# A change to a kernel

A Trainium2 kernel in raw Bass. Each change is traced through the code before it is run; then its result is given, and at the end why.

## The inputs

From the reference program:

~~~python
kernel_name = 'mk_gnn_resnorm_d2_gnn_r32_51dab5'
~~~

The reference program's inputs, by name, type and shape:

~~~text
x: float32 [96, 1024]
src: int32 [3072]
dst: int32 [3072]
edge_type_5: int32 [3072]
edge_type_8: int32 [3072]
L0_gnn_edge_type_weights: float32 [4]
L0_gnn_wq: float32 [1024, 1024]
L0_gnn_bq: float32 [1024]
L0_gnn_wk: float32 [1024, 1024]
L0_gnn_bk: float32 [1024]
L0_gnn_wv: float32 [1024, 1024]
L0_gnn_bv: float32 [1024]
L0_gnn_wiq: float32 [1024, 1024]
L0_gnn_biq: float32 [1024]
L0_gnn_wik: float32 [1024, 1024]
L0_gnn_bik: float32 [1024]
L0_gnn_wiv: float32 [1024, 1024]
L0_gnn_biv: float32 [1024]
L0_gnn_wo: float32 [1024, 1024]
L0_gnn_bo: float32 [1024]
L1_gnn_weight: float32 [8, 1024, 1024]
L1_gnn_root: float32 [1024, 1024]
L1_gnn_bias: float32 [1024]
L1_gnn_w_gate: float32 [2048, 1024]
L1_gnn_b_gate: float32 [1024]
~~~

## The kernel

This version passes the check below. Parts that the changes do not touch are left out, as marked.

~~~python
from contextlib import ExitStack
import concourse.bass as bass
from concourse import mybir
NODES = 96
EDGES = 3072
FEATURES = 1024
HEADS = 16
HEAD_DIM = FEATURES // HEADS
RELATIONS = 8
CLASSES = 4
P = 128
# ... lines 12 to 17 stand in the diff
MATRICES = 18
RAW_SLOTS = 2 * QUARTERS
SPLIT_SLOTS = 4
PLAIN = (0, 4)
MIXED = 7
EDGE_CHUNKS = EDGES // P
SPAN = CHUNKS * NODES
K, Q, K2, Q2, V, V2, OUT, ROOT, REL0 = range(9)
GATE_X, GATE_U = MATRICES - 2, MATRICES - 1
HEADS_PER_GROUP = 4
# ... lines 28 to 41 left out
def gnn_block(nc, weights, xT, x, edge_rows, edge_pair, type_weights, bias_T, bias_rows, out):
# ... lines 43 to 46 left out
    GROUP = HEADS_PER_GROUP * NODES
    with ExitStack() as ctx:
        def sb(name, shape, dt):
            return ctx.enter_context(nc.sbuf_tensor(name, shape, dt))
        def sem(name):
            return ctx.enter_context(nc.semaphore(name))
        raw = sb("raw", [P, RAW_SLOTS, QUARTER], f32)
        high = sb("high", [P, SPLIT_SLOTS, FEATURES], f32r)
        low = sb("low", [P, SPLIT_SLOTS, FEATURES], f32r)
        full_op = [sb(f"full_op{s}", [P, SPAN], f32) for s in range(3)]
# ... lines 57 to 61 left out
        src_hot = area[:, 8832:9984].bitcast(bf16)
# ... lines 63 to 68 left out
        means = area[:, 0:RELATIONS * SPAN]
        tanh_u = area[0:NODES, 6144:7168]
        tanh_less_x = area[0:NODES, 7168:8192]
        twice_x1 = area[0:NODES, 8192:9216]
        adj = area[0:NODES, 9216:9984]
        natural = sb("natural", [NODES, FEATURES], f32)
        resid = sb("resid", [NODES, FEATURES], f32)
        x1 = sb("x1", [NODES, FEATURES], f32)
# ... lines 77 to 92 left out
        index = sb("index", [P, CLASSES * NODES], i16)
# ... lines 94 to 96 left out
        edge_c = sb("edge_c", [P, 4, EDGE_CHUNKS], f32)
# ... lines 98 to 112 left out
        bias_of = sb("bias_of", [NODES, NODES], f32)
        degree = sb("degree", [NODES, RELATIONS], f32)
        degree_inv = sb("degree_inv", [NODES, RELATIONS], f32)
        mask = sb("mask", [NODES, NODES], f32)
# ... lines 117 to 126 stand in the diff
        TR = 4
        U = 4
        X1_T = 2
        SCORE_BANKS = [6, 2, 3, 7]
        PV_BANKS = [4, 5, 2, 3]
# ... lines 132 to 138 stand in the diff
        split_free = sem("split_free")
        high_ready = sem("high_ready")
        low_ready = sem("low_ready")
        full_ready = sem("full_ready")
# ... lines 143 to 151 left out
        first_in = sem("first_in")
        v_natural = sem("v_natural")
        v_transposed, v_full, v_high = sem("v_transposed"), sem("v_full"), sem("v_high")
        attn_full, attn_high = sem("attn_full"), sem("attn_high")
        opened_ready = sem("opened_ready")
        rows_clear = sem("rows_clear")
# ... lines 158 to 163 stand in the diff
        kind_a, kind_e, kind_l = sem("kind_a"), sem("kind_e"), sem("kind_l")
        scores_ready = sem("scores_ready")
        max_ready = sem("max_ready")
# ... lines 167 to 173 left out
        degree_ready, diag_ready, inverse_ready = sem("degree_ready"), sem("diag_ready"), sem("inverse_ready")
        adj_ready, adj_high_ready, adj_low_ready = sem("adj_ready"), sem("adj_high_ready"), sem("adj_low_ready")
        resid_ready = sem("resid_ready")
# ... lines 177 to 189 stand in the diff
        def used(matrix):
            return SPLIT_SLOTS + splits_before(matrix + 1)
        def split_chunks(matrix):
            todo = [c for c in range(CHUNKS) if c not in plain_chunks(matrix)]
            return [(n, c, matrix % 2 * QUARTERS + c // CHUNKS_PER_QUARTER, c % CHUNKS_PER_QUARTER * FEATURES,
                     (splits_before(matrix) + n) % SPLIT_SLOTS) for n, c in enumerate(todo)]
        block = ctx.enter_context(nc.Block())
        @block.sync
        def _(sp):
            sp.dma_start(full_op[X_OP][:, :], xT).then_inc(xT_in, 16)
            sp.dma_start(raw[:, 0, 0:FEATURES], weights[0, :, 0:FEATURES]).then_inc(first_in, 16)
            sp.dma_start(raw[:, 0, FEATURES:QUARTER], weights[0, :, FEATURES:QUARTER]).then_inc(raw_in[0], 16)
            for slot in range(1, RAW_SLOTS):
                sp.dma_start(raw[:, slot, :], weights[slot, :, :]).then_inc(raw_in[slot], 16)
                if slot == 2:
                    sp.dma_start(biases[:, :, :], bias_T).then_inc(biases_in, 16)
            sp.dma_start(resid[:, :], x).then_inc(x_in, 16)
            sp.wait_ge(rows_clear, 1)
            for r in range(3):
                sp.dma_start(rows[32 * r:32 * r + 1, :], bias_rows[r:r + 1, :]).then_inc(rows_in, 16)
            def load_pair(before, trip, step):
                for slot in range(RAW_SLOTS):
                    parity, quarter = divmod(slot, QUARTERS)
                    matrix, last = before + parity, quarter * CHUNKS_PER_QUARTER + CHUNKS_PER_QUARTER - 1
                    made = splits_before(matrix) + sum(c not in plain_chunks(matrix) for c in range(last + 1))
                    if any(c // CHUNKS_PER_QUARTER == quarter for c in plain_chunks(matrix)):
                        sp.wait_ge(split_free, trip * step + (SPLIT_SLOTS + made))
                    else:
                        sp.wait_ge(low_ready, trip * step + made)
                    src = weights[(before + 2) * QUARTERS + slot:, :, :][bass.ds(trip * RAW_SLOTS, 1), :, :]
                    sp.dma_start(raw[:, slot, :], src.rearrange("a p n -> (a p) n")).then_inc(raw_in[slot], 16)
            with sp.Fori(0, 3) as trip:
                load_pair(K, trip, 2 * splits(K))
# ... lines 223 to 231 stand in the diff
            nc.gpsimd.memset(ident[:, :], 0.0).then_inc(split_free, SPLIT_SLOTS)
            nc.gpsimd.memset(not_later[:, :, :], BIG_KEY).then_inc(consts, 1)
            pool.wait_ge(consts, 1)
# ... lines 235 to 255 left out
        def _(act):
# ... lines 257 to 260 left out
            def split_high(matrix, ns, trip=None):
                for n, chunk, slot, at, ring in [x for x in split_chunks(matrix) if x[0] in ns]:
                    loads, taken = arrivals(matrix), splits_before(matrix) + n + 1
                    if trip is not None:
                        loads, taken = trip * 16 + loads, trip * (2 * CHUNKS) + taken
                    act.wait_ge(raw_in[slot], loads)
                    act.wait_ge(split_free, taken)
                    nc.scalar.copy(high[:, ring, :], raw[:, slot, at:at + FEATURES]).then_inc(high_ready, 1)
            def copy_natural(matrix, bank, before):
                act.wait_ge(split_free, used(matrix))
                if before:
                    act.wait_ge(transposed, before)
                nc.scalar.copy(natural[:, :].rearrange("n (b f) -> n b f", b=HALVES),
                               psum[0:NODES, bank:bank + 2, :]).then_inc(natural_ready, 1)
# ... lines 275 to 287 left out
            nc.scalar.activation(kind_exp[:, :], kind_abs[:, :], ACT.Exp, scale=-1.0).then_inc(kind_e, 1)
            act.wait_ge(kind_e, 1)
            act.wait_ge(consts, CONST_ALL)
            nc.scalar.activation(kind_log[:, :], kind_exp[:, :], ACT.Ln,
                                 bias=ones[0:NODES, 0:1]).then_inc(kind_l, 1)
# ... lines 293 to 300 left out
            def exponentials(group):
                act.wait_ge(max_ready, group + 1)
                for h in range(group * HEADS_PER_GROUP, (group + 1) * HEADS_PER_GROUP):
                    cols = slice(h * NODES, (h + 1) * NODES)
                    last = nc.scalar.activation(probs[:, cols], probs[:, cols], ACT.Exp,
                                                bias=neg_max[:, h:h + 1], accum_out=exp_sum[:, h:h + 1])
                last.then_inc(exp_ready, 1)
            def copy_probs_T(group):
                act.wait_ge(probs_T_ready, group + 1)
                nc.scalar.copy(probs_T[:, group * GROUP:(group + 1) * GROUP],
                               psum[0:NODES, SCORE_BANKS[group], 0:GROUP]).then_inc(probs_T_copied, 1)
            def high_half(s, half, full, made):
                cols = slice(half * GROUP, (half + 1) * GROUP)
                act.wait_ge(full, half + 1)
                nc.scalar.copy(high_op[s][:, cols], full_op[s][:, cols]).then_inc(made, 1)
# ... lines 316 to 319 left out
            nc.scalar.copy(rows_high, rows[:, :]).then_inc(rows_high_ready, 1)
# ... lines 321 to 325 left out
            for half, cols in enumerate(HALF_COLS):
                nc.scalar.copy(natural[:, cols], psum[0:NODES, half, :]).then_inc(v_natural, 1)
            exponentials(1)
            high_half(X_OP, 0, v_full, v_high)
            high_half(X_OP, 1, v_full, v_high)
# ... lines 331 to 337 stand in the diff
            split_high(V2, range(5, 6))
            split_high(OUT, range(1))
            copy_probs_T(2)
            act.wait_ge(split_free, used(V2))
            nc.scalar.copy(v2.rearrange("n (b f) -> n b f", b=HALVES),
                           psum[0:NODES, 0:2, :]).then_inc(v2_ready, 1)
            copy_probs_T(3)
# ... lines 345 to 351 stand in the diff
            act.wait_ge(opened_ready, 3)
            for half, cols in enumerate(HALF_COLS):
                act.wait_ge(x1_ready, half + 1)
                nc.scalar.copy(x1_high[:, cols], x1[:, cols]).then_inc(x1_high_ready, 1)
            high_from_psum(X_OP, 0, 5)
            high_from_psum(X_OP, 1, 6)
            split_high(ROOT, range(3, 5))
# ... lines 359 to 374 stand in the diff
                split_high(REL0, range(1, CHUNKS), trip)
                split_high(REL0 + 1, range(1), trip)
                mean_operand(1, trip * 2 + 1, trip * (2 * CHUNKS) + used(REL0 - 1))
                split_high(REL0 + 1, range(1, CHUNKS), trip)
            split_high(GATE_X, range(3))
            act.wait_ge(v_transposed, HALVES)
# ... lines 381 to 385 left out
            split_high(GATE_X, range(7, CHUNKS))
            split_high(GATE_U, range(2))
            nc.scalar.preload_act_table(ACT.Tanh)
            split_high(GATE_U, range(2, CHUNKS))
            nc.scalar.activation(tanh_u.rearrange("n (b f) -> n b f", b=HALVES), psum[0:NODES, U:U + 2, :],
                                 ACT.Tanh).then_inc(tanh_ready, 1)
# ... lines 392 to 397 stand in the diff
            def step(instruction):
                steps[0] += 1
                instruction.then_inc(dve_step, 1)
            def split_low(matrix, ns, trip=None):
                for n, chunk, slot, at, ring in [x for x in split_chunks(matrix) if x[0] in ns]:
                    made = splits_before(matrix) + n + 1
                    if trip is not None:
                        made = trip * (2 * CHUNKS) + made
                    dve.wait_ge(high_ready, made)
                    nc.vector.tensor_tensor(low[:, ring, :], raw[:, slot, at:at + FEATURES],
                                            high[:, ring, :].bitcast(f32), ALU.subtract).then_inc(low_ready, 1)
            def low_operand(s, n):
                dve.wait_ge(high_op_ready, n)
                nc.vector.tensor_tensor(low_op[s][:, :], full_op[s][:, :], high_op[s][:, :].bitcast(f32),
                                        ALU.subtract).then_inc(op_ready[s], 1)
            def low_from_psum(s, half, n):
                cols = slice(half * GROUP, (half + 1) * GROUP)
                dve.wait_ge(high_op_ready, n)
                nc.vector.tensor_tensor(low_op[s][:, cols], psum[:, X1_T + half, 0:GROUP],
                                        high_op[s][:, cols].bitcast(f32), ALU.subtract).then_inc(op_ready[s], 1)
            def biased_operand(s, n):
                dve.wait_ge(transposed, n + 1)
                nc.vector.tensor_tensor(
# ... lines 421 to 423 left out
                    .broadcast_to([P, 2, CHUNKS // 2, NODES]), ALU.add).then_inc(full_ready, 1)
# ... lines 425 to 429 left out
            nc.vector.scalar_tensor_tensor(kind_abs[:, :], kind[:, :], -1.0, kind[:, :],
                                           ALU.mult, ALU.max).then_inc(kind_a, 1)
# ... lines 432 to 440 left out
            dve.wait_ge(dve_step, steps[0])
            step(nc.vector.scalar_tensor_tensor(tmp_b[:, :], type5_c, CLASSES - 1.0, tmp_a[:, :], ALU.add, ALU.add))
            step(nc.vector.tensor_scalar(count_w[:, :], count_at[:, :], PACK - 1.0, 1.0, ALU.mult, ALU.add))
            dve.wait_ge(dve_step, steps[0])
            step(nc.vector.tensor_tensor(digit[:, :], tmp_b[:, :], powers[:, :].bitcast(bf16), ALU.mult))
            step(nc.vector.scalar_tensor_tensor(tmp_a[:, :], count_at[:, :], -4.0, type8_c, ALU.mult, ALU.add))
            dve.wait_ge(dve_step, steps[0])
            step(nc.vector.scalar_tensor_tensor(count_at[:, :], tmp_a[:, :], float(NODES), dst_c, ALU.mult, ALU.add))
            def nearest_later(banks):
                for n in banks:
                    dve.wait_ge(keys_ready, n + 1)
# ... lines 452 to 458 stand in the diff
            dve.wait_ge(kind_l, 1)
            step(nc.vector.scalar_tensor_tensor(kind_bias[:, :], kind[:, :], 0.0, kind_log[:, :], ALU.max, ALU.add))
            nearest_later(range(3, 6))
            dve.wait_ge(keys_used, EDGE_CHUNKS // 4)
            dve.wait_ge(dve_step, steps[0])
            step(nc.vector.scalar_tensor_tensor(mask_w[:, :], nearest[:, :], 0.0, digit[:, :], ALU.is_gt, ALU.mult))
            dve.wait_ge(dve_step, steps[0])
# ... lines 466 to 477 stand in the diff
            def count_hots(first, count):
                with dve.Fori(0, count // HOT_STEP) as i:
                    for chunk in (i * HOT_STEP + (first + n) for n in range(HOT_STEP)):
                        nc.vector.tensor_scalar(count_hot[:, bass.ds(chunk * GROUP, GROUP)], index[:, :],
# ... lines 482 to 493 stand in the diff
            split_low(K2, range(2, 4))
# ... lines 495 to 511 stand in the diff
            dve.wait_ge(history_read, 1)
            step(nc.vector.tensor_scalar(mask[:, :], history[:, :], 0.0, NO_EDGE, ALU.is_equal, ALU.mult))
            step(nc.vector.tensor_scalar(last_kind[:, :], history[:, :].bitcast(i32), KIND_BITS, None,
                                         ALU.bitwise_and))
            dve.wait_ge(dve_step, steps[0])
            for k in range(CLASSES):
                step(nc.vector.tensor_scalar(by_kind[:, k, :], last_kind[:, :], float(k << KIND_SHIFT),
                                             kind_bias[:, k:k + 1], ALU.is_equal, ALU.mult))
            dve.wait_ge(dve_step, steps[0])
            step(nc.vector.tensor_reduce(bias_of[:, :], by_kind[:, :, :].rearrange("s k d -> s d k"),
                                         axis=AX.X, op=ALU.add))
            dve.wait_ge(dve_step, steps[0])
# ... lines 524 to 528 left out
            def masked_scores(group):
                dve.wait_ge(scores_ready, group + 1)
                dve.wait_ge(dve_step, steps[0])
# ... lines 532 to 536 left out
                dve.wait_ge(dve_step, steps[0])
                nc.vector.tensor_reduce(group_cols(neg_max, group), head_view(group), axis=AX.X, op=ALU.max,
                                        negate=True).then_inc(max_ready, 1)
            def normalise(group):
                dve.wait_ge(exp_ready, group + 1)
                step(nc.vector.reciprocal(group_cols(exp_inv, group), group_cols(exp_sum, group)))
                dve.wait_ge(dve_step, steps[0])
                nc.vector.tensor_tensor(
                    head_view(group), head_view(group),
                    group_cols(exp_inv, group).unsqueeze(2).broadcast_to([NODES, HEADS_PER_GROUP, NODES]),
                    ALU.mult).then_inc(probs_ready, 1)
            def low_half(s, half, made):
                cols = slice(half * GROUP, (half + 1) * GROUP)
                dve.wait_ge(made, half + 1)
                nc.vector.tensor_tensor(low_op[s][:, cols], full_op[s][:, cols],
                                        high_op[s][:, cols].bitcast(f32), ALU.subtract).then_inc(op_ready[s], 1)
# ... lines 553 to 559 stand in the diff
            split_low(V2, range(1))
            normalise(0)
            split_low(V2, range(1, 2))
            for half in range(HALVES):
                dve.wait_ge(v_transposed, half + 1)
                nc.vector.tensor_tensor(
# ... lines 566 to 568 left out
                    .broadcast_to([P, CHUNKS // 2, NODES]), ALU.add).then_inc(v_full, 1)
# ... lines 570 to 576 left out
            nc.vector.tensor_tensor(rows_low, rows[:, :], rows_high.bitcast(f32),
                                    ALU.subtract).then_inc(rows_low_ready, 1)
# ... lines 579 to 583 left out
            for i in range(GROUPS):
                dve.wait_ge(pv_ready, i + 1)
                both = psum[:, PV_BANKS[i], 0:4 * NODES].rearrange("p (k h d) -> p k h d", k=2, h=2)
                into = full_op[0][:, :].rearrange("p (k d) -> p k d", k=CHUNKS)
                for h in range(2):
                    part = slice(h * HEAD_DIM, (h + 1) * HEAD_DIM)
                    last = nc.vector.tensor_tensor(
                        into[part, 2 * i:2 * i + 2, :], both[part, :, h, :],
                        biases[part, V2, 2 * i:2 * i + 2].unsqueeze(2).broadcast_to([HEAD_DIM, 2, NODES]), ALU.add)
                if i % 2:
                    last.then_inc(attn_full, 1)
                if i == 2:
                    low_half(0, 0, attn_high)
# ... lines 597 to 603 stand in the diff
            dve.wait_ge(split_free, used(OUT))
            for half, cols in enumerate(HALF_COLS):
                nc.vector.tensor_tensor(resid[:, cols], psum[0:NODES, half, :], resid[:, cols],
# ... lines 607 to 615 stand in the diff
            dve.wait_ge(dve_step, steps[0])
            for cols in HALF_COLS:
                nc.vector.tensor_scalar(x1[:, cols], resid[:, cols], moments[:, 0, 0:1], rstd[:, 0:1],
                                        ALU.subtract, ALU.mult).then_inc(x1_ready, 1)
# ... lines 620 to 625 left out
            dve.wait_ge(dve_step, steps[0])
            step(nc.vector.tensor_scalar(counts[:, GROUP:2 * GROUP], hi_count[:, :], ROUND, ROUND, ALU.add, ALU.subtract))
            dve.wait_ge(dve_step, steps[0])
            nc.vector.scalar_tensor_tensor(counts[:, 0:GROUP], counts_f[:, GROUP:2 * GROUP], -PACK, packed,
                                           ALU.mult, ALU.add).then_inc(counts_ready, 1)
            for half, cols in enumerate(HALF_COLS):
                dve.wait_ge(x1_high_ready, half + 1)
                nc.vector.tensor_tensor(x1_low[:, cols], x1[:, cols], x1_high[:, cols].bitcast(f32),
                                        ALU.subtract).then_inc(x1_low_ready, 1)
# ... lines 635 to 637 left out
            dve.wait_ge(dve_step, steps[0])
            step(nc.vector.reciprocal(degree_inv[:, :], degree[:, :]))
            dve.wait_ge(dve_step, steps[0])
            nc.vector.tensor_tensor(degree_diag.rearrange("d (r n) -> d r n", r=RELATIONS),
                                    ident[0:NODES, 0:NODES].unsqueeze(1).broadcast_to([NODES, RELATIONS, NODES]),
# ... lines 643 to 648 stand in the diff
                cols = slice(half * GROUP, (half + 1) * GROUP)
                last = nc.vector.tensor_tensor(adj[:, cols], psum[0:NODES, bank, 0:GROUP], counts_f[:, cols], ALU.mult)
            last.then_inc(adj_ready, 1)
            dve.wait_ge(adj_ready, 1)
# ... lines 653 to 677 stand in the diff
                split_low(REL0, range(1, CHUNKS), trip)
                split_low(REL0 + 1, range(1), trip)
                mean_low_operand(1, trip * 2 + 1, trip * 2 + 7)
                split_low(REL0 + 1, range(1, CHUNKS), trip)
            split_low(GATE_X, range(6))
            low_from_psum(0, 0, 14)
            split_low(GATE_X, range(6, 7))
            low_from_psum(0, 1, 15)
            split_low(GATE_X, range(7, CHUNKS))
# ... lines 687 to 749 stand in the diff
                    b, at = divmod(k, CHUNKS // 2)
                    last = nc.tensor.transpose(psum[:, bank + b, at * NODES:(at + 1) * NODES],
                                               source[:, k * P:(k + 1) * P], ident[0:NODES, 0:NODES])
                return last
            def transpose_product(n):
# ... lines 755 to 757 left out
                else:
                    pe.wait_ge(keys_used, EDGE_CHUNKS // 4)
                transposes(TR, natural).then_inc(transposed, 1)
            def open_with_bias(acc, row):
                at = 32 * row
                for b in range(HALVES):
                    cols = slice(b * BANK, (b + 1) * BANK)
                    add(psum[0:NODES, acc + b, :], ones_r[at:at + 1, :], rows_high[at:at + 1, cols], start=True)
                    last = add(psum[0:NODES, acc + b, :], ones_r[at:at + 1, :], rows_low[at:at + 1, cols])
                last.then_inc(opened_ready, 1)
            def transpose_edges():
                pe.wait_ge(consts, CONST_IDENT)
                pe.wait_ge(edge_f_ready, 1)
                nc.tensor.transpose(psum[:, 6, 0:4 * EDGE_CHUNKS], edge_f[:, :],
                                    ident[0:4 * EDGE_CHUNKS, 0:4 * EDGE_CHUNKS]).then_inc(edges_T, 1)
            def key_differences(banks):
# ... lines 774 to 776 left out
                for bank in banks:
                    into = psum[:, KEY_BANKS[bank], :]
                    add(into, key_w[:, :], pair_b[:, bank * BANK:(bank + 1) * BANK], start=True)
                    for j in range(4):
                        edges = slice(bank * BANK + j * P, bank * BANK + (j + 1) * P)
                        add(into[:, j * P:(j + 1) * P], pair_b[:, edges], neg_key_w[:, :])
# ... lines 783 to 788 stand in the diff
                    last = add(psum[0:NODES, 6, 0:NODES], src_hot[:, nodes], mask_hot[:, nodes],
                               start=c == 0, stop=c == EDGE_CHUNKS - 1)
                last.then_inc(history_ready, 1)
            def count_edges(chunks):
                pe.wait_ge(count_hot_ready, chunks[-1] + 1)
                for c in chunks:
                    last = add(psum[0:NODES, 6, 0:GROUP], src_hot[:, c * NODES:(c + 1) * NODES],
                               count_hot[:, c * GROUP:(c + 1) * GROUP], start=c == 0, stop=c == EDGE_CHUNKS - 1)
                return last
            def sum_degrees():
                pe.wait_ge(counts_ready, 1)
                for r in range(RELATIONS):
                    last = add(psum[0:NODES, DEGREE_BANK, 2 * r:2 * r + 2], counts[:, r * NODES:(r + 1) * NODES],
                               ones_r[:, 0:2], start=True, stop=True)
                last.then_inc(degree_ready, 1)
            def spread_inverses():
                pe.wait_ge(diag_ready, 1)
                for half, bank in enumerate(INVERSE_BANKS):
                    last = add(psum[0:NODES, bank, 0:GROUP], ones[0:NODES, 0:NODES],
                               degree_diag[:, half * GROUP:(half + 1) * GROUP], start=True, stop=True)
                last.then_inc(inverse_ready, 1)
            def scores(groups):
                for group in groups:
                    if SCORE_BANKS[group] == 6:
                        pe.wait_ge(history_read, 1)
                    part = slice(group % 2 * HEAD_DIM, (group % 2 + 1) * HEAD_DIM)
                    for j in range(HEADS_PER_GROUP):
                        chunk, at = group // 2 * HEADS_PER_GROUP + j, j * NODES
                        nodes = slice(chunk * NODES, (chunk + 1) * NODES)
                        last = add(psum[0:NODES, SCORE_BANKS[group], at:at + NODES], full_op[1][part, nodes],
                                   full_op[0][part, nodes], start=True, stop=True)
                    last.then_inc(scores_ready, 1)
            def transpose_probs(groups):
                for group in groups:
                    pe.wait_ge(probs_ready, group + 1)
                    for j in range(HEADS_PER_GROUP):
                        at = j * NODES
                        last = nc.tensor.transpose(psum[0:NODES, SCORE_BANKS[group], at:at + NODES],
                                                   probs[:, group * GROUP + at:group * GROUP + at + NODES],
                                                   ident[0:NODES, 0:NODES])
                    last.then_inc(probs_T_ready, 1)
            pe.wait_ge(xT_in, 16)
            product(K, X_OP, 0, before={1: lambda: pe.wait_ge(op_ready[X_OP], 1)},
                    between={2: transpose_edges, 4: lambda: key_differences(range(3)),
# ... lines 833 to 835 left out
            product(K2, 0, 0, before={0: lambda: pe.wait_ge(full_ready, K + 1), 1: lambda: pe.wait_ge(op_ready[0], 1)},
                    between={2: lambda: transpose_product(Q)})
            product(Q2, 1, 2, before={0: lambda: pe.wait_ge(full_ready, Q + 1), 1: lambda: pe.wait_ge(op_ready[1], 1)},
                    between={2: lambda: transpose_product(K2)})
# ... lines 840 to 848 left out
            product(V2, X_OP, 0,
                    before={0: lambda: pe.wait_ge(v_full, 1), 1: lambda: pe.wait_ge(op_ready[X_OP], 2),
                            4: lambda: pe.wait_ge(op_ready[X_OP], 3)},
                    between={4: lambda: transpose_probs([1]), 6: lambda: transpose_probs([2])})
# ... lines 853 to 858 left out
            for i in range(GROUPS):
                for k in range(2):
                    chunk = 2 * i + k
                    last = add(psum[:, PV_BANKS[i], k * 2 * NODES:(k + 1) * 2 * NODES],
# ... lines 863 to 865 left out
                last.then_inc(pv_ready, 1)
            pe.wait_ge(rows_low_ready, 1)
            open_with_bias(0, 0)
            product(OUT, 0, 0, opened=True,
                    before={0: lambda: pe.wait_ge(attn_full, 1), 1: lambda: pe.wait_ge(op_ready[0], 2),
# ... lines 871 to 873 left out
            pe.wait_ge(resid_ready, HALVES)
            open_with_bias(0, 2)
            for half in range(HALVES):
                pe.wait_ge(x1_ready, half + 1)
                transposes(X1_T, x1, range(half * CHUNKS // 2, (half + 1) * CHUNKS // 2)).then_inc(transposed, 1)
            count_edges(range(17, EDGE_CHUNKS)).then_inc(counts_packed, 1)
            def sum_means(ks):
                for k in ks:
                    pe.wait_ge(x1_low_ready, 1 + k // (CHUNKS // 2))
                    pe.wait_ge(adj_low_ready, 1)
# ... lines 884 to 894 stand in the diff
                        last = add(into, x1_high[:, chunk], adj_low[:, cols], stop=True)
                    last.then_inc(mean_sum, 1)
            product(ROOT, X_OP, U, opened=True, ends=False,
                    before={0: lambda: pe.wait_ge(op_ready[X_OP], 4), 4: lambda: pe.wait_ge(op_ready[X_OP], 5)},
                    between={0: sum_degrees, 2: spread_inverses, 4: lambda: sum_means(range(CHUNKS))})
            with pe.Fori(0, RELATIONS // 2) as trip:
                pe.wait_ge(op_ready[0], trip + 4)
                product(REL0, 0, U, opened=True, trip=trip)
# ... lines 903 to 916 stand in the diff
           L1_gnn_b_gate):
    import numpy as np
    import concourse.bacc as bacc
# ... lines 920 to 950 left out
~~~

## The check

Each version is built for the chip and then run in the instruction-level simulator with its race detector on. The run must end, and the outputs must be finite and agree with the reference within bounds. A version can fail by a data race, a semaphore race, a deadlock, NaN or inf, wrong values, a read of memory that it has not written, or a refusal by the build. The simulator fills memory that was never written with NaN and refuses most reads of bytes that still belong to an earlier tile.

## Change 1, to the kernel above

~~~diff
--- before.py
+++ after.py
@@ -12,6 +12,7 @@
 CHUNKS = FEATURES // P
 BANK = 512
 HALVES = FEATURES // BANK
+STATS_COLS = BANK // 2
 QUARTERS = 4
 CHUNKS_PER_QUARTER = CHUNKS // QUARTERS
 QUARTER = CHUNKS_PER_QUARTER * FEATURES
@@ -117,10 +118,12 @@
         neg_max = sb("neg_max", [NODES, HEADS], f32)
         exp_sum = sb("exp_sum", [NODES, HEADS], f32)
         exp_inv = sb("exp_inv", [NODES, HEADS], f32)
-        stats = sb("stats", [NODES, 2, HALVES, 6], f32)
+        stats = sb("stats", [NODES, HALVES, 6], f32)
+        z_stats = sb("z_stats", [NODES, FEATURES // STATS_COLS, 6], f32)
         moments = sb("moments", [NODES, 2, 2], f32)
         std = sb("std", [NODES, 2], f32)
         rstd = sb("rstd", [NODES, 2], f32)
+        shift = sb("shift", [NODES, 1], f32)
         eps = sb("eps", [NODES, 1], f32)
         psum = ctx.enter_context(nc.psum_tensor("psum", [P, 8, BANK], f32))
         ACC = [0, 2]
@@ -132,7 +135,7 @@
         KEY_BANKS = [2, 3, 4, 5, 7, 6]
         DEGREE_BANK = 7
         INVERSE_BANKS = [7, 6]
-        MEAN_BANKS = [(6, 7), (2, 3)]
+        MEAN_BANKS = [6, 2]
         def span(t):
             return psum[:, t:t + 2, 0:SPAN // 2]
         raw_in = [sem(f"raw_in{n}") for n in range(RAW_SLOTS)]
@@ -158,6 +161,7 @@
         rows_high_ready, rows_low_ready = sem("rows_high_ready"), sem("rows_low_ready")
         keys_ready = sem("keys_ready")
         keys_used = sem("keys_used")
+        src_hot_ready = sem("src_hot_ready")
         mask_hot_ready = sem("mask_hot_ready")
         count_hot_ready = sem("count_hot_ready")
         history_ready, history_read = sem("history_ready"), sem("history_read")
@@ -177,13 +181,15 @@
         var_ready, std_ready = sem("var_ready"), sem("std_ready")
         x1_ready, x1_high_ready, x1_low_ready = sem("x1_ready"), sem("x1_high_ready"), sem("x1_low_ready")
         mean_sum = sem("mean_sum")
-        mean_out = [sem("mean_out_scalar"), sem("mean_out_vector")]
+        mean_out = sem("mean_out")
         tanh_ready = sem("tanh_ready")
         z_ready = sem("z_ready")
-        out_ready = sem("out_ready")
+        shift_ready = sem("shift_ready")
+        out_ready = [sem("out_ready_vector"), sem("out_ready_scalar")]
         out_done = sem("out_done")
         dve_step = sem("dve_step")
         X_OP = 2
+        Z_PARTS = [slice(0, BANK), slice(BANK, BANK + STATS_COLS), slice(BANK + STATS_COLS, FEATURES)]
         HALF_COLS = [slice(half * BANK, (half + 1) * BANK) for half in range(HALVES)]
         def arrivals(matrix):
             return 16 * (matrix // 2 + 1)
@@ -223,9 +229,8 @@
             load_pair(OUT, 0, 0)
             with sp.Fori(0, 4) as trip:
                 load_pair(REL0, trip, 2 * splits(REL0))
-            for half in range(HALVES):
-                sp.wait_ge(out_ready, half + 1)
-                sp.dma_start(out[:, HALF_COLS[half]], resid[:, HALF_COLS[half]]).then_inc(out_done, 16)
+            sp.wait_ge(out_ready[0], 1)
+            sp.dma_start(out[:, HALF_COLS[0]], resid[:, HALF_COLS[0]]).then_inc(out_done, 16)
             sp.wait_ge(out_done, 16 * HALVES)
         @block.gpsimd
         def _(pool):
@@ -331,7 +336,6 @@
             split_high(V2, range(3, 4))
             exponentials(2)
             exponentials(3)
-            nc.scalar.preload_act_table(ACT.Sqrt)
             split_high(V2, range(4, 5))
             copy_probs_T(0)
             copy_probs_T(1)
@@ -345,7 +349,9 @@
             split_high(OUT, range(1, 3))
             high_half(0, 0, attn_full, attn_high)
             high_half(0, 1, attn_full, attn_high)
-            split_high(OUT, range(3, 6))
+            split_high(OUT, range(3, 4))
+            nc.scalar.preload_act_table(ACT.Sqrt)
+            split_high(OUT, range(4, 6))
             split_high(ROOT, range(3))
             act.wait_ge(var_ready, 1)
             nc.scalar.activation(std[:, 0:1], moments[:, 0, 1:2], ACT.Sqrt, bias=eps[:, :]).then_inc(std_ready, 1)
@@ -359,16 +365,15 @@
             act.wait_ge(adj_ready, 1)
             nc.scalar.copy(adj_high[:, :], adj).then_inc(adj_high_ready, 1)
             split_high(ROOT, range(5, CHUNKS))
-            means_v = means.rearrange("p (r k d) -> p r k d", r=RELATIONS, k=CHUNKS)
+            means_v = means.rearrange("p (b r k d) -> p b r k d", b=2, r=RELATIONS // 2, k=CHUNKS)
             for k in range(CHUNKS):
                 act.wait_ge(mean_sum, k + 1)
-                nc.scalar.copy(means_v[:, 0:4, k, :], psum[:, MEAN_BANKS[k % 2][0], 0:GROUP].rearrange(
-                    "p (r d) -> p r d", r=4)).then_inc(mean_out[0], 1)
+                nc.scalar.copy(means_v[:, :, :, k, :], span(MEAN_BANKS[k % 2]).rearrange(
+                    "p b (r d) -> p b r d", r=RELATIONS // 2)).then_inc(mean_out, 1)
             def mean_operand(s, relation, free):
+                act.wait_ge(mean_out, CHUNKS)
                 act.wait_ge(split_free, free)
                 nc.scalar.copy(high_op[s][:, :], means[:, bass.ds(relation * SPAN, SPAN)]).then_inc(high_op_ready, 1)
-            act.wait_ge(mean_out[1], CHUNKS)
-            act.wait_ge(mean_out[0], CHUNKS)
             with act.Fori(0, RELATIONS // 2) as trip:
                 split_high(REL0, range(1), trip)
                 mean_operand(0, trip * 2, trip * (2 * CHUNKS) + used(REL0 - 2))
@@ -392,6 +397,11 @@
             nc.scalar.preload_act_table(ACT.Sqrt)
             act.wait_ge(var_ready, 2)
             nc.scalar.activation(std[:, 1:2], moments[:, 1, 1:2], ACT.Sqrt, bias=eps[:, :]).then_inc(std_ready, 1)
+            act.wait_ge(shift_ready, 1)
+            nc.scalar.activation(resid[:, HALF_COLS[1]], resid[:, HALF_COLS[1]], ACT.Identity,
+                                 bias=shift[:, :], scale=rstd[:, 1:2]).then_inc(out_ready[1], 1)
+            act.wait_ge(out_ready[1], 1)
+            act.dma_start(out[:, HALF_COLS[1]], resid[:, HALF_COLS[1]]).then_inc(out_done, 16)
         @block.vector
         def _(dve):
             steps = [0]
@@ -452,7 +462,16 @@
                     nc.vector.tensor_reduce(nearest[:, 4 * n:4 * n + 4],
                                             psum[:, KEY_BANKS[n], :].rearrange("p (c j) -> p c j", c=4),
                                             axis=AX.X, op=ALU.min, apply_absolute_value=True).then_inc(keys_used, 1)
+            def src_hots(chunks):
+                n = len(chunks)
+                last = nc.vector.tensor_tensor(
+                    src_hot[:, chunks[0] * NODES:(chunks[-1] + 1) * NODES].rearrange("p (c s) -> p c s", c=n),
+                    index[:, 0:NODES].unsqueeze(1).broadcast_to([P, n, NODES]),
+                    edge_c[:, 0, chunks[0]:chunks[-1] + 1].unsqueeze(2).broadcast_to([P, n, NODES]), ALU.is_equal)
+                last.then_inc(src_hot_ready, 1)
+            src_hots(range(EDGE_CHUNKS // 2))
             split_low(K, range(4, 5))
+            src_hots(range(EDGE_CHUNKS // 2, EDGE_CHUNKS))
             nearest_later(range(3))
             split_low(K, range(5, 6))
             split_low(Q, range(1))
@@ -466,12 +485,10 @@
             dve.wait_ge(biases_in, 16)
             def column(t, chunk):
                 return t[:, bass.ds(chunk, 1)]
-            HOT_STEP = 3
+            HOT_STEP = 6
             def mask_hots(first, count):
                 with dve.Fori(0, count // HOT_STEP) as i:
                     for chunk in (i * HOT_STEP + (first + n) for n in range(HOT_STEP)):
-                        nc.vector.tensor_scalar(src_hot[:, bass.ds(chunk * NODES, NODES)], index[:, 0:NODES],
-                                                edge_c[:, 0, bass.ds(chunk, 1)], None, ALU.is_equal)
                         nc.vector.tensor_scalar(mask_hot[:, bass.ds(chunk * NODES, NODES)], index[:, 0:NODES],
                                                 edge_c[:, 1, bass.ds(chunk, 1)], column(mask_w, chunk),
                                                 ALU.is_equal, ALU.mult).then_inc(mask_hot_ready, 1)
@@ -482,12 +499,11 @@
                                                 column(count_at, chunk), column(count_w, chunk), ALU.is_equal,
                                                 ALU.mult).then_inc(count_hot_ready, 1)
             split_low(Q, range(1, 2))
-            mask_hots(0, 3)
+            mask_hots(0, 6)
             split_low(Q, range(2, 4))
             biased_operand(0, K)
             split_low(Q, range(4, 5))
             low_operand(0, 2)
-            mask_hots(3, 3)
             split_low(Q, range(5, 6))
             split_low(K2, range(2))
             mask_hots(6, 6)
@@ -495,17 +511,15 @@
             biased_operand(1, Q)
             split_low(K2, range(4, 5))
             low_operand(1, 3)
-            mask_hots(12, 3)
             split_low(K2, range(5, 6))
             split_low(Q2, range(2))
-            mask_hots(15, 9)
+            mask_hots(12, 12)
             split_low(Q2, range(2, 4))
             biased_operand(0, K2)
             split_low(Q2, range(4, 5))
-            count_hots(0, 3)
             split_low(Q2, range(5, 6))
             split_low(V, range(2))
-            count_hots(3, 9)
+            count_hots(0, 6)
             dve.wait_ge(history_ready, 1)
             nc.vector.scalar_tensor_tensor(history[:, :], ident[0:NODES, 0:NODES], 7.0 / 16.0,
                                            psum[0:NODES, 6, 0:NODES], ALU.mult, ALU.max).then_inc(history_read, 1)
@@ -553,7 +567,7 @@
             split_low(V, range(2, 4))
             biased_operand(1, Q2)
             split_low(V, range(4, 5))
-            count_hots(12, 6)
+            count_hots(6, 6)
             masked_scores(0)
             split_low(V, range(5, 6))
             masked_scores(1)
@@ -597,7 +611,7 @@
                     split_low(OUT, range(1, 2))
             low_half(0, 1, attn_high)
             split_low(OUT, range(2, 4))
-            count_hots(18, 6)
+            count_hots(12, 12)
             split_low(OUT, range(4, 6))
             split_low(ROOT, range(3))
             dve.wait_ge(x_in, 16)
@@ -607,9 +621,9 @@
                                         ALU.add).then_inc(resid_ready, 1)
             for half, cols in enumerate(HALF_COLS):
                 dve.wait_ge(resid_ready, half + 1)
-                step(nc.vector.bn_stats(stats[:, 0, half, :], resid[:, cols]))
-            dve.wait_ge(dve_step, steps[0])
-            nc.vector.bn_aggr(moments[:, 0, :], stats[:, 0, :, :].rearrange("p b s -> p (b s)")).then_inc(var_ready, 1)
+                step(nc.vector.bn_stats(stats[:, half, :], resid[:, cols]))
+            dve.wait_ge(dve_step, steps[0])
+            nc.vector.bn_aggr(moments[:, 0, :], stats[:, :, :].rearrange("p b s -> p (b s)")).then_inc(var_ready, 1)
             dve.wait_ge(std_ready, 1)
             step(nc.vector.reciprocal(rstd[:, 0:1], std[:, 0:1]))
             dve.wait_ge(var_ready, 1)
@@ -643,6 +657,7 @@
                                     degree_inv[:, :].unsqueeze(2).broadcast_to([NODES, RELATIONS, NODES]),
                                     ALU.mult).then_inc(diag_ready, 1)
             split_low(ROOT, range(3, 5))
+            step(nc.vector.tensor_scalar(twice_x1, x1[:, :], 2.0, None, ALU.mult))
             dve.wait_ge(counts_ready, 1)
             dve.wait_ge(inverse_ready, 1)
             for half, bank in enumerate(INVERSE_BANKS):
@@ -653,25 +668,12 @@
             dve.wait_ge(adj_high_ready, 1)
             nc.vector.tensor_tensor(adj_low[:, :], adj, adj_high[:, :].bitcast(f32),
                                     ALU.subtract).then_inc(adj_low_ready, 1)
-            means_v = means.rearrange("p (r k d) -> p r k d", r=RELATIONS, k=CHUNKS)
-            def copy_means(ks):
-                for k in ks:
-                    dve.wait_ge(mean_sum, k + 1)
-                    nc.vector.tensor_copy(means_v[:, 4:8, k, :], psum[:, MEAN_BANKS[k % 2][1], 0:GROUP].rearrange(
-                        "p (r d) -> p r d", r=4)).then_inc(mean_out[1], 1)
-            split_low(ROOT, range(5, 6))
-            copy_means(range(2))
-            split_low(ROOT, range(6, 7))
-            copy_means(range(2, 4))
-            split_low(ROOT, range(7, 8))
-            step(nc.vector.tensor_scalar(twice_x1, x1[:, :], 2.0, None, ALU.mult))
-            copy_means(range(4, CHUNKS))
+            split_low(ROOT, range(5, CHUNKS))
             def mean_low_operand(s, relation, n):
+                dve.wait_ge(mean_out, CHUNKS)
                 dve.wait_ge(high_op_ready, n)
                 nc.vector.tensor_tensor(low_op[s][:, :], means[:, bass.ds(relation * SPAN, SPAN)],
                                         high_op[s][:, :].bitcast(f32), ALU.subtract).then_inc(op_ready[s], 1)
-            dve.wait_ge(mean_out[0], CHUNKS)
-            dve.wait_ge(mean_out[1], CHUNKS)
             with dve.Fori(0, RELATIONS // 2) as trip:
                 split_low(REL0, range(1), trip)
                 mean_low_operand(0, trip * 2, trip * 2 + 6)
@@ -687,63 +689,66 @@
             split_low(GATE_U, range(CHUNKS))
             dve.wait_ge(tanh_ready, 1)
             step(nc.vector.tensor_tensor(tanh_less_x, tanh_u, x1[:, :], ALU.subtract))
-            for half, cols in enumerate(HALF_COLS):
+            for n, cols in enumerate(Z_PARTS):
                 dve.wait_ge(dve_step, steps[0])
-                dve.wait_ge(z_ready, half + 1)
-                step(nc.vector.tensor_tensor(resid[:, cols], psum[0:NODES, half, :], tanh_less_x[:, cols], ALU.mult))
+                dve.wait_ge(z_ready, n + 1)
+                bank, at = divmod(cols.start, BANK)
+                step(nc.vector.tensor_tensor(resid[:, cols], psum[0:NODES, bank, at:at + cols.stop - cols.start],
+                                             tanh_less_x[:, cols], ALU.mult))
                 dve.wait_ge(dve_step, steps[0])
                 step(nc.vector.tensor_tensor(resid[:, cols], resid[:, cols], twice_x1[:, cols], ALU.add))
                 dve.wait_ge(dve_step, steps[0])
-                step(nc.vector.bn_stats(stats[:, 1, half, :], resid[:, cols]))
-            dve.wait_ge(dve_step, steps[0])
-            nc.vector.bn_aggr(moments[:, 1, :], stats[:, 1, :, :].rearrange("p b s -> p (b s)")).then_inc(var_ready, 1)
+                for q in range(cols.start // STATS_COLS, cols.stop // STATS_COLS):
+                    step(nc.vector.bn_stats(z_stats[:, q, :], resid[:, q * STATS_COLS:(q + 1) * STATS_COLS]))
+            dve.wait_ge(dve_step, steps[0])
+            nc.vector.bn_aggr(moments[:, 1, :], z_stats[:, :, :].rearrange("p b s -> p (b s)")).then_inc(var_ready, 1)
+            dve.wait_ge(var_ready, 2)
             dve.wait_ge(std_ready, 2)
             step(nc.vector.reciprocal(rstd[:, 1:2], std[:, 1:2]))
-            dve.wait_ge(var_ready, 2)
-            dve.wait_ge(dve_step, steps[0])
-            for cols in HALF_COLS:
-                nc.vector.tensor_scalar(resid[:, cols], resid[:, cols], moments[:, 1, 0:1], rstd[:, 1:2],
-                                        ALU.subtract, ALU.mult).then_inc(out_ready, 1)
+            dve.wait_ge(dve_step, steps[0])
+            nc.vector.scalar_tensor_tensor(shift[:, :], moments[:, 1, 0:1], -1.0, rstd[:, 1:2],
+                                           ALU.mult, ALU.mult).then_inc(shift_ready, 1)
+            nc.vector.tensor_scalar(resid[:, HALF_COLS[0]], resid[:, HALF_COLS[0]], moments[:, 1, 0:1],
+                                    rstd[:, 1:2], ALU.subtract, ALU.mult).then_inc(out_ready[0], 1)
         @block.tensor
         def _(pe):
             def add(into, lhsT, rhs, start=False, stop=False):
                 return nc.tensor.matmul(into, lhsT, rhs, start=start, stop=stop, skip_group_check=True)
-            def product(matrix, s, acc, opened=False, ends=True, trip=None, before={}, between={}, by_half=CHUNKS):
+            def product(matrix, s, acc, opened=False, ends=True, trip=None, before={}, between={}, by_part=CHUNKS):
                 split = {c: (n, ring) for n, c, _, _, ring in split_chunks(matrix)}
-                order = [(c, b) for c in range(by_half) for b in range(HALVES)]
-                order += [(c, b) for b in range(HALVES) for c in range(by_half, CHUNKS)]
-                for c, b in order:
+                order = [(c, part) for c in range(by_part) for part in HALF_COLS]
+                order += [(c, part) for part in Z_PARTS for c in range(by_part, CHUNKS)]
+                for c, part in order:
+                    bank, first_col = divmod(part.start, BANK)
+                    into = psum[0:NODES, acc + bank, first_col:first_col + part.stop - part.start]
+                    opens, closes = part.start == 0, part.stop == FEATURES
                     nodes = slice(c * NODES, (c + 1) * NODES)
                     first, final = c == 0 and not opened, c == CHUNKS - 1 and ends
-                    if b == 0 and c in before:
+                    if opens and c in before:
                         before[c]()
                     if c not in split:
-                        slot, k = matrix % 2 * QUARTERS + c // CHUNKS_PER_QUARTER, c % CHUNKS_PER_QUARTER
-                        if b == 0:
-                            if matrix == K and c == 0:
-                                pe.wait_ge(first_in, 16)
-                            else:
-                                pe.wait_ge(raw_in[slot], arrivals(matrix))
-                        at = k * FEATURES + b * BANK
-                        add(psum[0:NODES, acc + b, :], full_op[s][:, nodes], raw[:, slot, at:at + BANK],
-                            start=first)
+                        slot, at = matrix % 2 * QUARTERS + c // CHUNKS_PER_QUARTER, c % CHUNKS_PER_QUARTER * FEATURES
+                        if opens and matrix == K and c == 0:
+                            pe.wait_ge(first_in, 16)
+                        elif opens:
+                            pe.wait_ge(raw_in[slot], arrivals(matrix))
+                        add(into, full_op[s][:, nodes], raw[:, slot, at + part.start:at + part.stop], start=first)
                     else:
                         n, ring = split[c]
                         made = splits_before(matrix) + n + 1
                         if trip is not None:
                             made = trip * (2 * CHUNKS) + made
-                        if b == 0:
+                        if opens:
                             pe.wait_ge(low_ready, made)
                         for lhsT, rhs in ((high_op, high), (low_op, high), (high_op, low)):
-                            last = add(psum[0:NODES, acc + b, :], lhsT[s][:, nodes],
-                                       rhs[:, ring, b * BANK:(b + 1) * BANK],
+                            last = add(into, lhsT[s][:, nodes], rhs[:, ring, part],
                                        start=first and lhsT is high_op and rhs is high,
                                        stop=final and rhs is low)
                         if matrix == GATE_U and final:
                             last.then_inc(z_ready, 1)
-                        elif b == 1:
+                        elif closes:
                             last.then_inc(split_free, 1)
-                    if b == 1 and c in between:
+                    if closes and c in between:
                         between[c]()
             def transposes(bank, source, ks=range(CHUNKS)):
                 for k in ks:
@@ -783,6 +788,7 @@
                     add(into, ident_b[:, :], not_later[:, :, :].rearrange("p c j -> p (c j)"),
                         stop=True).then_inc(keys_ready, 1)
             def cell_histories():
+                pe.wait_ge(src_hot_ready, 2)
                 pe.wait_ge(mask_hot_ready, EDGE_CHUNKS)
                 for c in range(EDGE_CHUNKS):
                     nodes = slice(c * NODES, (c + 1) * NODES)
@@ -884,11 +890,10 @@
                     if k == 1:
                         pe.wait_ge(op_ready[X_OP], 5)
                     if k >= 2:
-                        pe.wait_ge(mean_out[0], k - 1)
-                        pe.wait_ge(mean_out[1], k - 1)
+                        pe.wait_ge(mean_out, k - 1)
                     for half in range(2):
                         cols = slice(half * GROUP, (half + 1) * GROUP)
-                        into = psum[:, MEAN_BANKS[k % 2][half], 0:GROUP]
+                        into = psum[:, MEAN_BANKS[k % 2] + half, 0:GROUP]
                         chunk = slice(k * P, (k + 1) * P)
                         add(into, x1_high[:, chunk], adj_high[:, cols], start=True)
                         add(into, x1_low[:, chunk], adj_high[:, cols])
@@ -903,14 +908,13 @@
                 pe.wait_ge(op_ready[1], trip + 2)
                 product(REL0 + 1, 1, U, opened=True, trip=trip)
             def transpose_u():
-                pe.wait_ge(mean_out[0], CHUNKS)
-                pe.wait_ge(mean_out[1], CHUNKS)
+                pe.wait_ge(mean_out, CHUNKS)
                 pe.wait_ge(natural_ready, 5)
                 transposes(X1_T, natural).then_inc(transposed, 1)
             product(GATE_X, X_OP, 0, opened=True, ends=False, between={2: transpose_u})
             product(GATE_U, 0, 0, opened=True,
                     before={0: lambda: pe.wait_ge(op_ready[0], 8), 4: lambda: pe.wait_ge(op_ready[0], 9)},
-                    by_half=CHUNKS - 3)
+                    by_part=CHUNKS - 3)
 def kernel(x, src, dst, edge_type_5, edge_type_8, L0_gnn_edge_type_weights, L0_gnn_wq, L0_gnn_bq, L0_gnn_wk,
            L0_gnn_bk, L0_gnn_wv, L0_gnn_bv, L0_gnn_wiq, L0_gnn_biq, L0_gnn_wik, L0_gnn_bik, L0_gnn_wiv,
            L0_gnn_biv, L0_gnn_wo, L0_gnn_bo, L1_gnn_weight, L1_gnn_root, L1_gnn_bias, L1_gnn_w_gate,
~~~

### Trace

1. Hunks in order.
- `STATS_COLS` = 256.
- `stats` [96,2,6], new `z_stats` [96,4,6], new `shift` [96,1].
- `MEAN_BANKS` = [6, 2].
- New semaphores `src_hot_ready`, `shift_ready`; one `mean_out`; `out_ready` becomes a pair.
- `Z_PARTS` = 0:512, 512:768, 768:1024.
- SP stores half 0 only.
- The Sqrt preload moves later on ACT.
- ACT copies both mean banks; `mean_out` wait moves into `mean_operand`.
- ACT normalises and stores half 1.
- DVE `src_hots` writes `src_hot` earlier, in two instructions.
- `HOT_STEP` = 6; `mask_hots` and `count_hots` are regrouped.
- `stats` reindexed; `twice_x1` moves earlier; `copy_means` removed.
- The final multiply, add and `bn_stats` run in three parts.
- PE `product` loops over column parts; `cell_histories` waits on `src_hot_ready`; `sum_means` and `transpose_u` use the single `mean_out`.

2. `src_hots`. The write covers `src_hot[:, 0:1152]`, then `1152:2304` bf16. `area[:, 8832:9984]` is 1152 f32 = 2304 bf16, so it is in bounds. `src_hot_ready` reaches 2, as `cell_histories` demands. Both inputs start at partition 0. They are i16 `index` against f32 `edge_c`, with step-0 broadcasts; DVE computes in fp32 internally, and the values stay below 96.
Are the inputs written before this earlier read? The printed DVE chain before it reads `type5_c`, `type8_c` and `dst_c` behind `dve.wait_ge(dve_step, steps[0])`. Whether these are views of `edge_c`, written by one stepped instruction, lies in left-out lines. The DVE wait covering `index` is also left out. Earlier users of `area[8832:9984]` are not printed.

3. Mask counts. The calls are `mask_hots(0,6)`, `(6,6)`, `(12,12)`: 1, 1 and 2 trips, chunks 0–5, 6–11, 12–23. That gives 24 increments, equal to `EDGE_CHUNKS`. The last call sits where `mask_hots(15, 9)` sat, so PE's wait for 24 is met at the same program point.

4. Count hots, cumulative `count_hot_ready` on DVE.
- Before `history_ready`: old 12, new 6.
- Before `masked_scores(0)`: old 18, new 12.
- After `split_low(OUT, range(2, 4))`: 24 in both.
Does PE wait for a count that DVE now issues too late? `count_edges` waits on `count_hot_ready >= chunks[-1] + 1`. The only printed call is `count_edges(range(17, EDGE_CHUNKS))`, needing 24, after the OUT product. Another call must end at chunk 16 and needs 17. That count now arrives only inside `count_hots(12, 12)`.
`count_edges` accumulates into `psum[0:NODES, 6, 0:GROUP]`, and `SCORE_BANKS[0]` is 6. There `scores` and `transpose_probs` write and `copy_probs_T(0)` reads. Counting therefore starts only after `copy_probs_T(0)`, in V2 or later.
The printed V2 `between` holds only `transpose_probs`. The remaining places are lines 853–858, before the PV loop, and lines 871–873, inside or after OUT. Both are left out.

5. The two placements. A call needing 17 before the PV loop would hang: DVE waits on `pv_ready` before reaching `count_hots(12, 12)`.
For a call in OUT's `between` at chunk c, `PLAIN = (0, 4)` suggests split index n=0..5 maps to chunks 1, 2, 3, 5, 6, 7 (`plain_chunks` is left out). DVE issues lows n=1..3 (chunks 2, 3, 5) before `count_hots(12, 12)`. `split_low(OUT, range(2, 4))` needs `high_ready` from ACT's `split_high(OUT, range(3, 4))`. That waits on `split_free >= splits_before(OUT)+4`. With the initial 4, this is met once all of V2's slots are freed, so it needs no progress in OUT. DVE thus reaches `count_hots(12, 12)` without PE advancing past V2, PV and the attention operands. A call anywhere inside OUT only stalls. The printed lines show no cycle.
`low_operand`-style waits in that stretch are unchanged.

6. `twice_x1` = `area[0:96, 8192:9216]`, now written after `split_low(ROOT, range(3, 5))`. Columns 8832–9216 overlap `src_hot`, last read by `count_edges(range(17, 24))`, which increments `counts_packed`. The DVE `counts` instructions precede the write in program order and consume that bank through `packed`; the wait itself is in lines 620–625, left out.
`degree_diag` is read by `spread_inverses`, and DVE waits on `inverse_ready` only after the moved line. An alias of `degree_diag` with 8192:9216 would race; its definition is left out. `adj` starts at 9216 and is disjoint.
The read of `x1`: `x1_low` waits on `x1_high_ready` 1 and 2, which ACT raises after `act.wait_ge(x1_ready, half + 1)`. Both halves are ordered. The moved `step` raises `steps[0]` earlier, and every later wait uses the running value.

7. Means. `span(6)` = `psum[:, 6:8, 0:384]` and `span(2)` = banks 2–3; `SPAN // 2` = 384 = `GROUP`. The destination has b=2, r=4, k=8, d=96, total 6144. The slice at k is [128,2,4,96], with offset b·3072 + r·768 + k·96, so relation 4b+r lies at (4b+r)·768, the old layout. It has three free dimensions.
For k=0, PE writes banks 6 and 7 and ACT copies after `mean_sum >= 1`. For k=2, PE waits on `mean_out >= 1`, the copy of k=0. For k=7, it waits on 6, the copy of k=5 from banks 2–3. Only ACT increments `mean_out`, in order.
The removed DVE waits on `mean_sum` guarded only the removed copies. `mean_operand`, `mean_low_operand` and `transpose_u` each wait for 8, a constant that stays satisfied inside the loops.
ACT runs `split_high(ROOT, range(5, 8))` before the copies. n=7 needs PE to free n=3, which precedes `sum_means` at chunk 4. DVE's `split_low(ROOT, range(5, 8))` depends only on those highs, so nothing cycles.

8. `product`. With `by_part` = 8 the second list is empty, `opens` equals b==0 and `closes` equals b==1, so behaviour is as before.
For GATE_U, chunks 0–4 run by half, and chunks 5–7 run for each of three parts. `opened=True` keeps `start` false, so no written-bit is cleared. `z_ready` increments three times, at c=7 of each part.
Part 0 writes bank 0, columns 0:512. Part 1 writes bank 1, columns 0:256. Part 2 writes bank 1, columns 256:512.

9. Bank 1. DVE at n=1 passes `dve.wait_ge(z_ready, 2)` once part 1 ends. It reads `psum[0:NODES, 1, 0:256]`, with `bank, at = divmod(512, 512)` = (1, 0). PE goes straight into part 2 with no wait: `opens` is false for start 768. It issues nine matmuls into `psum[0:NODES, 1, 256:512]`.
Both touch bank 1, partitions 0–95, the same three quadrants. No semaphore runs from that DVE read to PE, and the read waits for 2, not 3.
The Trainium skill, "PSUM — Partial Sum Buffer", states that two engines on one bank and quadrant collide even on disjoint columns. It says guarding must go by bank, not address. The old code read bank 0 while PE wrote bank 1, then read bank 1 only after its last write. The new read and part 2's writes are unordered on every schedule, whether or not they overlap in time.

10. Tail. `z_stats` q runs 0,1 | 2 | 3, each of 256 columns, each after a `dve_step` wait. `shift` follows `var_ready >= 2` and the reciprocal's step. ACT waits on `shift_ready`, which follows `rstd` and the half-1 statistics; x·rstd − mean·rstd is the same formula. ACT's DMA waits on `out_ready[1]`. `out_done` gets 16 from each store, and SP waits for 32.
`preload_act_table(ACT.Sqrt)` moves past the exponentials and still precedes the first Sqrt.

11. Ranking. The bank-1 conflict of step 9 follows from printed lines alone and holds on every schedule. A hang from step 5 or a race from steps 2 and 6 would come earlier, but each rests on left-out lines. A pass would need the detector to track bytes rather than banks, and the check counts bank conflicts as races. The forecast is a data race on PSUM bank 1 during GATE_U.

Verdict before the run: it fails with a data race (chance of passing: 17 in 100).

### Result

The version failed with a data race.

~~~text
PsumBankConflict: PSUM bank conflict (core 0): DVE READ(psum) and the earlier PE WRITE(psum) both use PSUM bank 1, partitions 0-31, and nothing orders them: the earlier instruction is PE instruction #1068 and engine DVE is only synchronized with PE instructions through #1059.
Prior Instruction I-2425 :  PE Matmult out=[dt.float32@psum_set+768:[[4096, 96], [1, 256]]] in=[dt.float32r@low_set+1792:[[4096, 128], [1, 256]], dt.float32r@high_op0_set+672:[[768, 128], [1, 96]]] start_tensor_calc=False stop_tensor_calc=True tile_size=(128, 128) tile_position=(0, 0)  update:S[z_ready]++1
Current Instruction I-1401 : DVE TensorTensor wait:S[z_ready]>=2 out=[dt.float32@resid_set+512:[[1024, 96], [1, 256]]] in=[dt.float32@psum_set+512:[[4096, 96], [1, 256]], dt.float32@area_set+7680:[[9984, 96], [1, 256]]] op=AluOpType.mult  update:S[dve_step]++1
~~~

## Trying a fix

Step 9 found this. DVE I-1401 reads bank 1 on `z_ready` >= 2 while PE I-2425, part 2's closing matmul in `GATE_U`, writes it unordered. Every bank 1 read must await its last write, count 3; delaying DVE's wait supplies that without holding PE.

~~~diff
--- before.py
+++ after.py
@@ -692,5 +692,5 @@
             for n, cols in enumerate(Z_PARTS):
                 dve.wait_ge(dve_step, steps[0])
-                dve.wait_ge(z_ready, n + 1)
+                dve.wait_ge(z_ready, len(Z_PARTS) if n else 1)
                 bank, at = divmod(cols.start, BANK)
                 step(nc.vector.tensor_tensor(resid[:, cols], psum[0:NODES, bank, at:at + cols.stop - cols.start],
~~~

Part 0 still starts at count 1 and reads bank 0 while PE writes bank 1. Parts 1 and 2 now start at count 3, after the last `GATE_U` matmul. PE waits on nothing in this loop, so no cycle arises. The remaining risk is the tail, which may not have been checked before the stop: four-group `bn_aggr`, `shift` and the ACT store. Its printed waits are complete, so a pass is likely. Chance of passing: 90 in 100.

The patched version passed the check.

The run confirms that waiting for count 3 removes the conflict and that the tail passes in the simulator; the patched version was not run on a chip. The patch cures the fault. It gives up the multiply of columns 512:768 during part 2, and no wait now stops at count 2. "Every bank 1 read must await its last write" is stricter than the rule: the read at count 2 could stay if part 2's matmuls waited for it, at the price of holding PE.

## Why change 1 failed

The deciding rule comes from the Trainium skill, "PSUM — Partial Sum Buffer": two engines must be kept apart per bank and quadrant, not per address. Before the change, each `z_ready` increment followed the last write to a whole bank.

On a chip the fault can show whenever the two accesses overlap in time: the page reports `PSUM_COLLISION` (status 1004) and wrong reads, on disjoint columns too.

The trace in hindsight. Step 9 decided it.

Step 10 is false in "moves past the exponentials": the preload already stood after `exponentials(3)`. It moves past the `copy_probs_T` calls to follow `split_high(OUT, range(3, 4))`.

Steps 2, 4, 5 and 6 rested on left-out lines, among them the wait for `index`, the `count_edges` call that ends at chunk 16, `plain_chunks`, and the definition of `degree_diag`. The patched version keeps `src_hots`, `count_hots(12, 12)` and the moved `twice_x1`, so those doubts gave no hang or race in the simulator. The runs showed no second fault.

To carry over. When a matmul output is cut into parts narrower than a PSUM bank so that another engine can read early, map each part to its bank and quadrants. Check that every matmul into the same bank and quadrants as the read, not only into the columns it reads, is ordered before the read by the reader's wait or after it by a wait on PE.
